# A change to a kernel

A Trainium2 kernel in raw Bass. Each change is traced through the code before it is run; then its result is given, and at the end why.

## The inputs

The reference program's inputs, by name, type and shape:

~~~text
x: float32 [8, 192, 48, 48]
L0_conv_in_proj_w: float32 [768, 192]
L0_conv_conv_w: float32 [384, 1, 3, 3]
L0_conv_conv_b: float32 [384]
L0_conv_x_proj_w: float32 [4, 44, 384]
L0_conv_dt_w: float32 [4, 384, 12]
L0_conv_dt_b: float32 [4, 384]
L0_conv_A_logs: float32 [1536, 16]
L0_conv_Ds: float32 [1536]
L0_conv_ln_w: float32 [384]
L0_conv_ln_b: float32 [384]
L0_conv_out_proj_w: float32 [192, 384]
L1_conv_w_qkv: float32 [576, 192]
L1_conv_b_qkv: float32 [576]
L1_conv_w_dw: float32 [576, 1, 3, 3]
L1_conv_b_dw: float32 [576]
L1_conv_w_proj: float32 [192, 192]
L1_conv_b_proj: float32 [192]
L1_conv_temperature: float32 [4, 1, 1]
~~~

## The kernel

This version passes the check below. Parts that the changes do not touch are left out, as marked.

~~~python
from contextlib import ExitStack
import numpy as np
import concourse.bass as bass
from concourse import mybir
F32 = mybir.dt.float32
BF16 = mybir.dt.bfloat16
ALU = mybir.AluOpType
ACT = mybir.ActivationFunctionType
ds = bass.ds
NB, C, H, W = 8, 192, 48, 48
L = H * W
CP = 96
CT = C // CP
DI = 384
J = DI // 128
K, N, R = 4, 16, 12
CH = 8 * W
NC = L // CH
HP = H + 2
PAD = HP * HP
JC = J * CH
HEADS, HD = 4, 48
PAIRS = HEADS // 2
MT = L // 128
QC = 2 * CH
QT = 6
GN_OPS = 21
LN65536 = 16.0 * float(np.log(2.0))
U = 0
DTS = U + 2 * J * L
DT0 = (64, 0, 96, 32)
ROWS = 4
ROWB = DTS + L
ROWC = ROWB + 2 * ROWS * CH
Y = ROWC + 2 * ROWS * CH
XS = Y + J * L
NH = 4
DEL, DU, HC, DBU, HB = (XS + i * JC for i in (0, 2, 4, 6, 10))
SCAN_END = HB + NH * JC
STG = Y
POOL_N = (1, 4, 6, 9, 12, 14)
DVE_N = tuple(i for i in range(N) if i not in POOL_N)
NP, ND = len(POOL_N), len(DVE_N)
Z = J * L
SQ = 0
XN0 = Y + J * L
PADS = PAD + 4
V = 0
XP2 = V + PAIRS * L
XN1 = XP2 + 3 * PADS
AREA = SCAN_END
X = AREA - CT * L
VT = X - MT * PAIRS * 128
KZ = VT - HEADS * L
Q = KZ - PAIRS * L
PB = Q - 4 * QC
XPAD = J * L
XF = XPAD + PADS + 8
WCUR = XF + CT * L
KS = XN1 + CT * L
# ... lines 61 to 63 left out
def build(nc, t, out):
    ctx = ExitStack()
    with ctx:
        def sb(name, shape, dt=F32):
            return ctx.enter_context(nc.sbuf_tensor(name, shape, dt))
        def sem(name):
            return ctx.enter_context(nc.semaphore(name))
# ... lines 71 to 76 left out
        d_sum = sb("d_sum", [128, J, 2])
# ... lines 78 to 91 left out
        b_pr = sb("b_pr", [CP, CT])
        t_q = sb("t_q", [128, PAIRS])
        t_all = sb("t_all", [128, HEADS])
        t_neg = sb("t_neg", [128, HEADS])
        hones = sb("hones", [128, 128])
        hind = sb("hind", [128, 2])
        ssel = sb("ssel", [128, 2])
        eps5 = sb("eps5", [128, 1])
        ntiny = sb("ntiny", [128, 1])
        stiny = sb("stiny", [128, 1])
        ones = sb("ones", [128, 1])
        ln_shift = sb("ln_shift", [128, 1])
        zeros = sb("zeros", [128, J])
        rows = nc.dram_tensor("bc_rows", (2, 4 * N, L), F32, kind="Internal").ap()
        hst = sb("hst", [128, N, J])
        gst = sb("gst", [CP, CT, 6, 6])
        gmv = sb("gmv", [CP, CT, 2])
        gdm = sb("gdm", [CP, CT])
        gd2 = sb("gd2", [CP, CT])
        gq = sb("gq", [CP, CT])
        gmean = sb("gmean", [CP, CT])
        glog = sb("glog", [CP, CT])
        grs = sb("grs", [CP, 2, CT])
        gnb = sb("gnb", [CP, 2, CT])
        area = sb("area", [128, AREA])
        ps = ctx.enter_context(nc.psum_tensor("ps", [128, 8, 512], F32))
        def ar(off, n, p0=0, p1=128):
            return area[p0:p1, off:off + n]
# ... lines 120 to 128 left out
        hb = ar(HB, NH * JC).rearrange("p (b j l) -> p b j l", b=NH, j=J)
# ... lines 130 to 150 left out
        consts = sem("consts")
        prepared = sem("prepared")
# ... lines 153 to 175 left out
        scan = sem("scan")
        dbus = sem("dbus")
        carry = sem("carry")
# ... lines 179 to 231 left out
        def alone(e):
            e.sem_inc(passed, 1)
        def barrier(e, b, i):
            alone(e)
            e.drain().then_inc(phase, 1)
            e.wait_ge(phase, b * 16 + 4 * (i + 1))
        def wait_stored(e, b):
            e.wait_ge(stored, b * 16 + 16)
        def wait_conv(e, b, j):
            e.wait_ge(conv, b * 54 + (18 * j + 18))
        def wait_cv2(e, b, i):
            e.wait_ge(cv2, b * 108 + (18 * i + 18))
        def snap(e, v):
            return v if isinstance(v, int) else e.snap(v)
        def conv_taps(e, base, i, done, src, dst, w, bias):
            base = snap(e, base + 18 * i)
            acc = dst.rearrange("p (h w) -> p h w", h=H)
            for tap in range(9):
                dy, dx = divmod(tap, 3)
                for half in range(2):
                    r = H // 2 * half
                    a, x = acc[:, r:r + H // 2], src[:, r + dy:r + dy + H // 2, dx:dx + W]
                    if tap == 0:
                        e.tensor_scalar(a, x, w[:, i, 0:1], bias[:, i:i + 1], ALU.mult, ALU.add).then_inc(done, 1)
                    else:
                        e.wait_ge(done, base + (2 * tap - 1 + half))
                        e.scalar_tensor_tensor(out=a, in0=x, scalar=w[:, i, tap:tap + 1], in1=a,
                                               op0=ALU.mult, op1=ALU.add).then_inc(done, 1)
        def conv_qkv(e, b, i):
            p, kind = divmod(i, 3)
            e.wait_ge(qk_ev, b * 36 + (6 * i + 6 + 2))
            conv_taps(e, b * 108, i, cv2, xp2[i % 3], (v_v[:, p], q_v[:, p], kz[:, 2 * p])[kind], w_dw, b_dw)
        def copy_vt(e, b, p, g):
            n = (min(4 * g + 4, MT) - 4 * g) * 128
            e.wait_ge(vt_mm, b * 10 + (5 * p + g + 1))
            e.activation(vt[:, p, 4 * g:min(4 * g + 4, MT)],
                         ps[:, 3 + g % 2, 0:n].rearrange("p (m c) -> p m c", c=128), ACT.Copy).then_inc(vt_ev, 1)
        def column_copy(e, b, j):
            wait_conv(e, b, J - 1)
            e.wait_ge(gel, b * 3 + (j + 1))
            return u_v[:, 1, j].rearrange("p (w h) -> p w h", w=W), u_v[:, 0, j].rearrange("p (h w) -> p w h", h=H)
        def walk(e, body):
            for k in range(K):
                last, nxt = ((k - 1, NC - 1) if k else None), ((k + 1, 0) if k < K - 1 else None)
                body(k, 0, 0, last, (k, 1))
                with e.Fori(0, 2) as cc:
                    c = e.snap(2 * cc)
                    body(k, c + 1, 1, (k, c), (k, c + 2))
                    body(k, c + 2, 0, (k, c + 1), (k, c + 3))
                body(k, NC - 1, 1, (k, NC - 2), nxt)
        def pos(k, c):
            return c * CH if k < 2 else (NC - 1) * CH - c * CH
        def rev(ap, k):
            return ap if k < 2 else ap[:, ::-1]
        ps3 = ps[:, 2:5, 0:CH]
        def y_chunk(k, c):
            if k % 2 == 0:
                return y_v[:, :, ds(pos(k, c), CH)]
            return y_v.rearrange("p j (h w) -> p j w h", h=H)[:, :, ds(c * 8 if k < 2 else (NC - 1) * 8 - c * 8, 8), :]
        def y_psum(k):
            p = ps[:, 5:8, 0:CH]
            return p if k % 2 == 0 else p.rearrange("p j (w h) -> p j w h", w=8)
        @block.sync
        def _(e):
            for dst, src in loads:
                e.dma_start(dst, src).then_inc(consts, 16)
            e.dma_start(xf, t["x"][0:1].rearrange("o (t p) l -> p (o t) l", p=CP)).then_inc(x_in, 16)
            def row_group(g, k, c, q, first, dst, landed):
                alone(e)
                e.dma_start(dst[:, q % 2], rows[k % 2:k % 2 + 1, 2 * N * (k // 2) + first + ROWS * q:
                                               2 * N * (k // 2) + first + ROWS * (q + 1), ds(pos(k, c), CH)]
                            .broadcast_to([128, ROWS, CH])).then_inc(landed[q % 2], 16)
            def b_group(g, k, c, q):
                e.wait_ge(dbus, g * 16 + (ROWS * q + ROWS))
                row_group(g, k, c, q, 0, row_b, b_in)
            def c_group(g, k, c, q):
                before = ROWS * ((q + 2) % 4) + ROWS
                e.wait_ge(hcp, g * NP + (NP * (q // 2) + sum(n < before for n in POOL_N)))
                alone(e)
                e.wait_ge(c_ps, g * ND + (ND * (q // 2) + sum(n < before for n in DVE_N)))
                row_group(g, k, c, q, N, row_c, c_in)
            def scan_rows(b):
                for o in range(2):
                    e.wait_ge(xp_dv, b * 12 + (6 * o + 8))
                    alone(e)
                    e.dma_start(rows[o], stage[:, o]).then_inc(rows_out[o], 16)
                e.wait_ge(rows_out[0], b * 16 + 16)
                alone(e)
                e.wait_ge(phase, b * 16 + 4)
                alone(e)
                b_group(e.snap(b * 24), 0, 0, 0)
                def body(k, c, par, last, nxt):
                    g = e.snap(b * 24 + (c + k * NC))
                    for q in range(4):
                        if q < 3:
                            b_group(g, k, c, q + 1)
                        elif nxt:
                            if nxt[0] != k and nxt[0] == 1:
                                e.wait_ge(rows_out[1], b * 16 + 16)
                                alone(e)
                            b_group(g + 1, *nxt, 0)
                        c_group(g, k, c, q)
                walk(e, body)
            def image(b, nxt):
                scan_rows(b)
                e.wait_ge(phase, b * 16 + 8)
                e.dma_start(x_v, t["x"][ds(b, 1)].rearrange("o (t p) l -> p (o t) l", p=CP)).then_inc(x_in, 16)
                wait_cv2(e, b, QT - 1)
                e.dma_start(xf, t["x"][ds(nxt, 1)].rearrange("o (t p) l -> p (o t) l", p=CP)).then_inc(x_in, 16)
                e.wait_ge(x2s, b * 12 + 16)
                e.dma_start(out[ds(b, 1)].rearrange("o (t p) l -> p (o t) l", p=CP), x_v).then_inc(stored, 16)
            with e.Fori(0, NB - 1) as b:
                image(b, b + 1)
                alone(e)
            image(NB - 1, NB - 1)
            e.wait_ge(stored, (NB + 1) * 16)
        @block.tensor
        def _(e):
            e.wait_ge(consts, 16 * len(loads))
            e.wait_ge(prepared, 13)
            def group_sum(b, q, step):
                e.wait_ge(gn_v, (b * 2 + q) * GN_OPS + (14 + 4 * step))
                e.matmul(ps[0:CP, 5, 8 * step:8 * step + CT], gmat[:], (gq[:], gmv[:, :, 0])[step == 0],
                         start=True, stop=True).then_inc(gn_p, 1)
            def in_proj_tile(n):
                e.wait_ge(w_st, n + 1)
                for q in range(3):
                    for s in range(2):
                        for k in range(CT):
                            m = e.matmul(ps[:, 2 * q + s, 0:CH], w_cur[:, k], xf[:, k, (2 * q + s) * CH:(2 * q + s + 1) * CH],
                                         start=k == 0, stop=k == CT - 1)
                    m.then_inc(in_mm, 1)
# ... lines 364 to 370 left out
            def front(b):
                for o in range(2):
                    e.wait_ge(gel if o == 0 else uwh, b * 3 + 3)
                    alone(e)
                    with e.Fori(0, 3) as cc:
                        for s in range(2):
                            e.wait_ge(xp_ev, b * 12 + cc * 2 + (6 * o + s + 1))
                            e.wait_ge(xp_dv, b * 12 + cc * 2 + (6 * o + s + 1))
                            for j in range(J):
                                m = e.matmul(ps[:, 2 * o + s, 0:CH], w_xp[:, j, o],
                                             u_v[:, o, j, ds(cc * 2 * CH + s * CH, CH)], start=j == 0, stop=j == J - 1)
                            m.then_inc(xp_mm, 1)
            def scan_phase(b):
                def delta_tile(k, c, j, bank=0):
                    e.matmul(ps[:, bank, 0:CH], w_dt[:, k, j * 128:(j + 1) * 128], dts[:, ds(pos(k, c), CH)],
                             start=True, stop=True).then_inc(dp_mm, 1)
                for j in range(J):
                    delta_tile(0, 0, j, 2 + j)
                def body(k, c, par, last, nxt):
                    g = e.snap(b * 24 + (c + k * NC))
                    g16, g3 = e.snap(g * 16), e.snap(g * 3)
                    gp, gd = e.snap(g * NP), e.snap(g * ND)
                    for i in range(N):
                        if i in POOL_N:
                            e.wait_ge(hcp, gp + (NP + POOL_N.index(i) + 1))
                            prod = hb[:, i % NH]
                        else:
                            e.wait_ge(hcs, gd + (1 + DVE_N.index(i) + 1))
                            prod = hc[:, DVE_N.index(i) % 2]
                        if i == 0:
                            e.wait_ge(yev, g + 1)
                        for j in range(J):
                            m = e.matmul(ps[:, 5 + j, 0:CH], ident[:], prod[:, j], start=i == 0, stop=i == N - 1)
                        m.then_inc(ysum, 1)
                        if nxt and i in (0, 2, 4):
                            e.wait_ge(dp_rd, g3 + (3 + i // 2))
                            delta_tile(*nxt, i // 2)
                        if i in (8, 10, 12):
                            j = (i - 8) // 2
                            if k == 0:
                                e.matmul(ps[:, 5 + j, 0:CH], d_diag[:, j], u_v[:, 0, j, ds(pos(k, c), CH)],
                                         start=False, stop=False)
                            else:
                                e.matmul(y_psum(k)[:, j], ident[:], y_chunk(k, c)[:, j], start=False, stop=False)
                walk(e, body)
            def back(b):
                alone(e)
                with e.Fori(0, 3) as cc:
                    for s in range(2):
                        e.wait_ge(cen, b * 6 + cc * 2 + (s + 1))
                        for j in range(J):
                            m = e.matmul(ps[:, 6 + s, 0:CH], mean_m[:], y_v[:, j, ds(cc * 2 * CH + s * CH, CH)],
                                         start=j == 0, stop=j == J - 1)
                        m.then_inc(mu_mm, 1)
                with e.Fori(0, 3) as cc:
                    for s in range(2):
                        e.wait_ge(sqs, b * 6 + cc * 2 + (s + 1))
                        e.wait_ge(nrm, b * 18 + cc * 6 + (3 * s + 3))
                        for j in range(J):
                            m = e.matmul(ps[:, s, 0:CH], mean_m[:], sq_v[:, j, ds(cc * 2 * CH + s * CH, CH)],
                                         start=j == 0, stop=j == J - 1)
                        m.then_inc(var_mm, 1)
                e.wait_ge(xnz, b * 2 + 2)
                e.wait_ge(cen, b * 6 + 8)
                alone(e)
                with e.Fori(0, 3) as cc:
                    for s in range(2):
                        for j in range(J):
                            e.wait_ge(z_ge, b * 18 + cc * 6 + (3 * s + j + 1))
                            for k in range(CT):
                                m = e.matmul(ps[:, 2 + 3 * s + j, 0:CH], w_in[:, k, DI + j * 128:DI + (j + 1) * 128],
                                             xn0[:, k, ds(cc * 2 * CH + s * CH, CH)], start=k == 0, stop=k == CT - 1)
                            m.then_inc(z_mm, 1)
                e.wait_ge(z_ge, b * 18 + 24)
                alone(e)
                with e.Fori(0, 3) as cc:
                    for s in range(2):
                        e.wait_ge(gate, b * 18 + cc * 6 + (3 * s + 3))
                        for h in range(CT):
                            e.wait_ge(x1s, b * 12 + cc * 4 + (2 * s + h + 1))
                            for j in range(J):
                                m = e.matmul(ps[0:CP, 2 * s + h, 0:CH], w_out[:, j, h * CP:(h + 1) * CP],
                                             y_v[:, j, ds(cc * 2 * CH + s * CH, CH)], start=j == 0, stop=j == J - 1)
                            m.then_inc(o_mm, 1)
# ... lines 455 to 459 left out
                def qkv(i):
                    with e.Fori(0, 3) as cc:
                        for s in range(2):
                            e.wait_ge(qk_ev, b * 36 + cc * 2 + (6 * i + s + 1))
                            for k in range(CT):
                                m = e.matmul(ps[:, 6 + s, 0:CH], w_qkv[:, k, i * 128:(i + 1) * 128],
                                             xn1[:, k, ds(cc * 2 * CH + s * CH, CH)], start=k == 0, stop=k == CT - 1)
                            m.then_inc(qk_mm, 1)
                def transpose_v(p, g):
                    if g >= 2:
                        e.wait_ge(vt_ev, b * 10 + (5 * p + g - 1))
                    for m in range(4 * g, min(4 * g + 4, MT)):
                        i = e.matmul(ps[:, 3 + g % 2, (m % 4) * 128:(m % 4) * 128 + 128],
                                     v_v[:, p, m * 128:(m + 1) * 128], ident[:], start=True, stop=True)
                    i.then_inc(vt_mm, 1)
                def q_norm(p, c):
                    if c == 0:
                        e.wait_ge(qsq, b * 4 + 2 * p + 1)
                    if c >= 2:
                        e.wait_ge(n_ac, b * 36 + (18 * p + 3 * c - 3))
                    e.matmul(ps[:, c % 2, 0:CH], hones[:], sqq[p][:, c * CH:(c + 1) * CH],
                             start=True, stop=True).then_inc(n_mm, 1)
                def k_norms(p):
                    e.wait_ge(qsq, b * 4 + 2 * p + 2)
                    for m in range(MT):
                        i = e.matmul(ps[:, 2, 2 * m:2 * m + 2], sqk[p][:, m * 128:(m + 1) * 128], hind[:],
                                     start=True, stop=True)
                    i.then_inc(n_mm, 1)
                def row_sums(p):
                    e.wait_ge(o_ev, b * 6 + (3 * p + 3 + 1))
                    for m in range(MT):
                        i = e.matmul(ps[:, 6 - 5 * p, 2 * m:2 * m + 2], q_v[:, p, m * 128:(m + 1) * 128], ssel[:],
                                     start=True, stop=True)
                    i.then_inc(r_mm, 1)
                def spread_inverses(p):
                    e.wait_ge(r_v, b * 4 + (2 * p + 2))
                    for g in range(5):
                        q = 5 * p + g
                        if g >= 2:
                            e.wait_ge(on, b * 10 + (q - 1))
                        for m in range(4 * g, min(4 * g + 4, MT)):
                            i = e.matmul(ps[:, 6 - 4 * p + g % 2, (m % 4) * 128:(m % 4) * 128 + 128],
                                         spread[:, p, m], ident[:], start=True, stop=True)
                        i.then_inc(r_mm, 1)
# ... lines 504 to 541 left out
                        def scores(w):
                            m, h = divmod(w, 2)
                            e.wait_ge(ex, base + (w + 1))
                            if p == 1 and w < 3:
                                e.wait_ge(in_ev, b * 9 + c * 3 + (3 * J + 1 + w))
                            for s in range(2):
                                i = e.matmul(ps[:, 2 * (w % 3) + s, 0:CH], kz[:, 2 * p + h, m * 128:(m + 1) * 128],
                                             q_v[:, p, ds(c * QC + s * CH, CH)], start=True, stop=True)
                            i.then_inc(s_mm, 1)
                        def values(w):
                            m, h = divmod(w, 2)
                            e.wait_ge(ex, base + (w + 4))
                            if w == 0:
                                e.wait_ge(o_ev, turn + 1)
                            for s in range(2):
                                i = e.matmul(ps[64 * h:64 * h + 64, 6 + s, 0:CH], vt[:, p, m, 64 * h:64 * h + 64],
                                             pb[:, w % 4, s * CH:(s + 1) * CH], start=m == 0, stop=m == MT - 1)
                            i.then_inc(pv, 1)
# ... lines 560 to 583 left out
                        wait_stored(e, b)
                        alone(e)
                    f(b)
                    barrier(e, b, i)
        @block.vector
        def _(e):
            e.memset(ones[:], 1.0).then_inc(prepared, 1)
            e.memset(eps5[:], 1e-5).then_inc(prepared, 1)
            e.memset(ntiny[:], -1e-24).then_inc(prepared, 1)
            e.memset(stiny[:], 65536e-24).then_inc(prepared, 1)
            e.memset(ln_shift[:], 0.5 * LN65536).then_inc(prepared, 1)
            e.wait_ge(consts, 16 * len(loads))
            e.memset(zeros[:], 0.0).then_inc(prepared, 1)
            e.scalar_tensor_tensor(out=t_neg[:], in0=t_all[:], scalar=-1.0, in1=t_all[:],
                                   op0=ALU.mult, op1=ALU.min).then_inc(prepared, 1)
            e.tensor_tensor(d_sum[:], d_skip[:, :, 0:2], d_skip[:, :, 2:4], ALU.add).then_inc(prepared, 1)
            e.wait_ge(prepared, 8)
            e.tensor_tensor(d_sum[:, :, 0], d_sum[:, :, 0], d_sum[:, :, 1], ALU.add).then_inc(prepared, 1)
            e.wait_ge(prepared, 9)
            for j in range(J):
                e.tensor_scalar(d_diag[:, j], ident[:], d_sum[:, j, 0:1], None, ALU.mult).then_inc(prepared, 1)
            e.wait_ge(exp_a, 1)
            e.tensor_scalar(a_neg[:], a_neg[:], -1.0, None, ALU.mult).then_inc(prepared, 1)
            for s, v in ((xp_dv, 2), (scan, 3), (hcs, 1), (yev, 1), (cen, 2), (x1s, 4), (x2s, 4), (nrm, 6), (stored, 16)):
                e.sem_inc(s, v)
            e.wait_ge(prepared, 13)
            def channel_stats(x):
                for k in range(CT):
                    for i in range(6):
                        e.bn_stats(gst[:, k, i], x[:, k, i * CH:(i + 1) * CH]).then_inc(gn_v, 1)
            def groupnorm(b, q, x, xn, between=lambda: None):
                g = snap(e, (b * 2 + q) * GN_OPS)
                e.wait_ge(gn_v, g + 12)
                alone(e)
                for k in range(CT):
                    e.bn_aggr(gmv[:, k], gst[:, k].rearrange("p a c -> p (a c)")).then_inc(gn_v, 1)
                e.wait_ge(gn_v, g + 14)
                e.wait_ge(gn_p, b * 4 + (2 * q + 1))
                e.tensor_tensor(gdm[:], gmv[:, :, 0], ps[0:CP, 5, 0:CT], ALU.subtract).then_inc(gn_v, 1)
                e.tensor_copy(gmean[:], ps[0:CP, 5, 0:CT]).then_inc(gn_v, 1)
                e.wait_ge(gn_v, g + 16)
                e.tensor_tensor(gd2[:], gdm[:], gdm[:], ALU.mult).then_inc(gn_v, 1)
                e.wait_ge(gn_v, g + 17)
                e.tensor_tensor(gq[:], gd2[:], gmv[:, :, 1], ALU.add).then_inc(gn_v, 1)
                between()
                e.wait_ge(gn_a, b * 4 + (2 * q + 2))
                e.scalar_tensor_tensor(out=gnb[:, q], in0=gmean[:], scalar=-1.0, in1=grs[:, q],
                                       op0=ALU.mult, op1=ALU.mult).then_inc(gn_v, 1)
                e.wait_ge(gn_v, g + 19)
                for k in range(CT):
                    e.tensor_scalar(xn[:, k], x[:, k], grs[:, q, k:k + 1], gnb[:, q, k:k + 1],
                                    ALU.mult, ALU.add).then_inc(gn_v, 1)
            def conv_tiles(b):
                e.wait_ge(pad0, b + 1)
                for j in range(J):
                    e.wait_ge(in_ev, b * 9 + (3 * j + 3))
                    conv_taps(e, b * 54, j, conv, xpad, u_v[:, 0, j], w_cv, b_cv)
# ... lines 641 to 644 left out
            def front(b):
                o, u = column_copy(e, b, 0)
                e.tensor_copy(o, u).then_inc(uwh, 1)
                for o in range(2):
                    alone(e)
                    with e.Fori(0, 3) as cc:
                        for s in range(2):
                            m = e.snap(b * 12 + cc * 2 + (6 * o + s))
                            e.wait_ge(xp_mm, m + 1)
                            e.tensor_copy(stage[:, o, ds(cc * 2 * CH + s * CH, CH)],
                                          ps[0:4 * N, 2 * o + s, 0:CH]).then_inc(xp_dv, 1)
            def scan_phase(b):
                def delta(g, par):
                    e.wait_ge(dp_a, g * 9 + 9)
                    e.scalar_tensor_tensor(out=dlt[:, par], in0=dlt[:, par], scalar=0.0, in1=du[:, par],
                                           op0=ALU.max, op1=ALU.add).then_inc(dp_v, 1)
                delta(e.snap(b * 24), 0)
                def body(k, c, par, last, nxt):
                    g = e.snap(b * 24 + (c + k * NC))
                    g16, g48, gd = e.snap(g * 16), e.snap(g * 48), e.snap(g * ND)
                    for i in range(N):
                        e.wait_ge(dbus, g16 + (8 + i + 1))
                        e.wait_ge(carry, g16 + (i + 1))
                        e.wait_ge(carry, g16 + (i + 13))
                        if (i - NH) % N in POOL_N:
                            e.wait_ge(ysum, g16 + (N + i - NH + 1))
                        for j in range(J):
                            e.wait_ge(da, g48 + (3 * i + j + 1))
                            e.tensor_tensor_scan(rev(hb[:, i % NH, j], k), rev(ps[:, 2 + j, 0:CH], k),
                                                 rev(dbu[:, i % NH, j], k), hst[:, i, j:j + 1],
                                                 ALU.mult, ALU.add).then_inc(scan, 1)
                        if i == 0 and last:
                            times_c(g - 1, N - 1)
                        if i >= 1:
                            times_c(g, i - 1)
                        if nxt and i == 11:
                            delta(g + 1, 1 - par)
                def times_c(g, i):
                    if i in POOL_N:
                        return
                    d = DVE_N.index(i)
                    n = DVE_N[d - 2] - (N if d < 2 else 0)
                    e.wait_ge(scan, g * 48 + (3 + 3 * i + 3))
                    e.wait_ge(c_ps, g * ND + (ND + d + 1))
                    e.wait_ge(ysum, g * 16 + (N + n + 1))
                    e.tensor_tensor(hc[:, d % 2], hb[:, i % NH], ps[:, 1:2, 0:CH].broadcast_to([128, J, CH]),
                                    ALU.mult).then_inc(hcs, 1)
                walk(e, body)
                times_c(e.snap(b * 24 + 23), N - 1)
            def back(b):
                alone(e)
                with e.Fori(0, 3) as cc:
                    for s in range(2):
                        o = y_v[:, :, ds(cc * 2 * CH + s * CH, CH)]
                        e.wait_ge(mu_mm, b * 6 + cc * 2 + (s + 1))
                        e.tensor_tensor(o, o, ps[:, 6 + s:7 + s, 0:CH].broadcast_to([128, J, CH]),
                                        ALU.subtract).then_inc(cen, 1)
                e.wait_ge(cen, b * 6 + 8)
                alone(e)
                with e.Fori(0, 3) as cc:
                    for s in range(2):
                        e.wait_ge(rsd, b * 12 + cc * 4 + (2 * s + 2))
                        for j in range(J):
                            o = y_v[:, j, ds(cc * 2 * CH + s * CH, CH)]
                            e.scalar_tensor_tensor(out=o, in0=o, scalar=ln_w[:, j:j + 1], in1=ps[:, s, 0:CH],
                                                   op0=ALU.mult, op1=ALU.mult).then_inc(nrm, 1)
                e.wait_ge(nrm, b * 18 + 24)
                alone(e)
                with e.Fori(0, 3) as cc:
                    for s in range(2):
                        for j in range(J):
                            o = y_v[:, j, ds(cc * 2 * CH + s * CH, CH)]
                            e.wait_ge(z_ge, b * 18 + cc * 6 + (3 * s + j + 7))
                            e.scalar_tensor_tensor(out=o, in0=o, scalar=ln_b[:, j:j + 1],
                                                   in1=z_v[:, j, ds(cc * 2 * CH + s * CH, CH)],
                                                   op0=ALU.add, op1=ALU.mult).then_inc(gate, 1)
                e.wait_ge(x_in, b * 32 + 32)
                alone(e)
                with e.Fori(0, 3) as cc:
                    for s in range(2):
                        for h in range(CT):
                            xo = x_v[:, h, ds(cc * 2 * CH + s * CH, CH)]
                            e.wait_ge(o_mm, b * 12 + cc * 4 + (2 * s + h + 1))
                            e.tensor_tensor(xo, xo, ps[0:CP, 2 * s + h, 0:CH], ALU.add).then_inc(x1s, 1)
                        for h in range(CT):
                            e.wait_ge(x1s, b * 12 + cc * 4 + (2 * s + h + 5))
                            e.bn_stats(gst[:, h, ds(cc * 2 + s, 1)].rearrange("p a c -> p (a c)"),
                                       x_v[:, h, ds(cc * 2 * CH + s * CH, CH)]).then_inc(gn_v, 1)
            def attention(b):
                groupnorm(b, 1, x_v, xn1)
                e.wait_ge(kclr, b + 1)
                def scale_q(p):
                    e.wait_ge(n_ac, b * 36 + (18 * p + 18))
                    wait_cv2(e, b, 3 * p + 1)
                    e.scalar_tensor_tensor(out=q_v[:, p], in0=q_v[:, p], scalar=t_q[:, p:p + 1], in1=sqq[p],
                                           op0=ALU.mult, op1=ALU.mult).then_inc(qn, 1)
                def invert_sums(p):
                    e.wait_ge(r_mm, b * 12 + (6 * p + 1))
                    e.reciprocal(kn[:, p], ps[:, 6 - 5 * p, 0:2 * MT]).then_inc(r_v, 1)
                    e.wait_ge(r_v, b * 4 + (2 * p + 1))
                    e.tensor_copy(spread[:, p].rearrange("p m (h c) -> p (m h) c", h=2),
                                  kn[:, p].rearrange("p (m c) -> p m c", c=1).broadcast_to([128, 2 * MT, 64]))\
                        .then_inc(r_v, 1)
                def divide(p):
                    for g in range(5):
                        n = (min(4 * g + 4, MT) - 4 * g) * 128
                        o = q_v[:, p, g * 512:g * 512 + n]
                        e.wait_ge(r_mm, b * 12 + (6 * p + g + 2))
                        e.tensor_tensor(o, o, ps[:, 6 - 4 * p + g % 2, 0:n], ALU.mult).then_inc(on, 1)
                def newton_k(p):
                    n = e.snap(b * 8 + 4 * p)
                    e.wait_ge(k_ac, b * 6 + (3 * p + 3))
                    e.tensor_tensor(kr, ksc[:, p], ksc[:, p], ALU.mult).then_inc(k_v, 1)
                    e.wait_ge(k_v, n + 1)
                    e.scalar_tensor_tensor(out=kr, in0=kn[:, p], scalar=1e-24, in1=kr,
                                           op0=ALU.add, op1=ALU.mult).then_inc(k_v, 1)
                    e.wait_ge(k_v, n + 2)
                    e.tensor_scalar(kr, kr, -0.5, 1.5, ALU.mult, ALU.add).then_inc(k_v, 1)
                    e.wait_ge(k_v, n + 3)
                    e.tensor_tensor(ksc[:, p], ksc[:, p], kr, ALU.mult).then_inc(k_v, 1)
                for i in range(3):
                    conv_qkv(e, b, i)
                wait_cv2(e, b, 2)
                e.wait_ge(vt_mm, b * 10 + 5)
                e.wait_ge(n_mm, b * 14 + 1)
                e.tensor_tensor(sqk[0], kz[:, 0], kz[:, 0], ALU.mult).then_inc(qsq, 1)
                scale_q(0)
                newton_k(0)
                for i in range(3, 6):
                    conv_qkv(e, b, i)
                    if i > 3:
                        wait_cv2(e, b, i)
                        a, sq = (q_v[:, 1], sqq[1]) if i == 4 else (kz[:, 2], sqk[1])
                        e.tensor_tensor(sq, a, a, ALU.mult).then_inc(qsq, 1)
                e.wait_ge(x_in, b * 32 + 48)
                channel_stats(xf)
# ... lines 781 to 787 left out
                divide(1)
                for c in range(NC):
                    for h in range(CT):
                        xo = x_v[:, h, c * CH:(c + 1) * CH]
                        e.wait_ge(p_mm, b * 12 + (2 * c + h + 1))
                        e.scalar_tensor_tensor(out=xo, in0=ps[0:CP, 4 + 2 * (c % 2) + h, 0:CH], scalar=b_pr[:, h:h + 1],
                                               in1=xo, op0=ALU.add, op1=ALU.add).then_inc(x2s, 1)
            with e.Fori(0, NB) as b:
                for i, f in enumerate((front, scan_phase, back, attention)):
                    if i == 1:
                        wait_stored(e, b)
                        alone(e)
                    f(b)
                    barrier(e, b, i)
        @block.scalar
        def _(e):
            e.wait_ge(consts, 16 * len(loads))
            e.activation(a_neg[:], a_neg[:], ACT.Exp).then_inc(exp_a, 1)
            for s, v in ((z_ge, 6), (qk_ev, 2), (ex, 3), (o_ev, 1), (xp_ev, 2), (c_ps, ND)):
                e.sem_inc(s, v)
            e.wait_ge(prepared, 13)
            def group_std(b, q):
                e.wait_ge(gn_p, b * 4 + (2 * q + 2))
                e.activation(glog[:], ps[0:CP, 5, 8:8 + CT], ACT.Ln, bias=eps5[0:CP]).then_inc(gn_a, 1)
                e.wait_ge(gn_a, b * 4 + (2 * q + 1))
                e.activation(grs[:, q], glog[:], ACT.Exp, scale=-0.5).then_inc(gn_a, 1)
            def pad_tile(n):
                for q in range(3):
                    e.wait_ge(in_mm, n * 3 + (q + 1))
                    e.activation(xpad[:, 16 * q + 1:16 * q + 17, 1:1 + W].rearrange("p (a h) w -> p a h w", a=2),
                                 ps[:, 2 * q:2 * q + 2, 0:CH].rearrange("p a (h w) -> p a h w", w=W),
                                 ACT.Copy).then_inc(in_ev, 1)
            e.preload_act_table_set("natural_log_exp_and_others")
            group_std(0, 0)
# ... lines 822 to 825 left out
            def front(b):
# ... lines 827 to 831 left out
                o, u = column_copy(e, b, 2)
                e.activation(o, u, ACT.Copy).then_inc(uwh, 1)
                for o in range(2):
                    with e.Fori(0, 3) as cc:
                        for s in range(2):
# ... lines 837 to 839 left out
                            e.activation(dts[64 - 64 * o:128 - 64 * o, ds(at, CH)], ps[64:128, q, 0:CH],
                                         ACT.Copy).then_inc(xp_ev, 1)
            def scan_phase(b):
                def softplus(g, par, k, op, j, bank=0):
                    x, y = dlt[:, par, j], du[:, par, j]
                    if op == "x":
                        e.wait_ge(dp_mm, g * 3 + (j + 1))
                        e.activation(x, ps[:, bank, 0:CH], ACT.Identity, bias=b_dt[:, j, k:k + 1]).then_inc(dp_rd, 1)
                    elif op == "abs":
                        e.wait_ge(dp_rd, g * 3 + (j + 1))
                        e.activation(y, x, ACT.Abs).then_inc(dp_a, 1)
                    elif op == "exp":
                        e.wait_ge(dp_a, g * 9 + (j + 1))
                        e.activation(y, y, ACT.Exp, scale=-1.0).then_inc(dp_a, 1)
                    else:
                        e.wait_ge(dp_a, g * 9 + (j + 4))
                        e.activation(y, y, ACT.Ln, bias=1.0).then_inc(dp_a, 1)
                when = {3: (("x", 0),), 4: (("abs", 0),), 5: (("x", 1),), 6: (("abs", 1),), 7: (("x", 2),),
                        8: (("abs", 2), ("exp", 0)), 9: (("exp", 1), ("exp", 2)), 10: (("ln", 0), ("ln", 1)),
                        11: (("ln", 2),)}
                def hold_state(k, c, i):
                    src = zeros[:] if isinstance(c, int) and c == NC - 1 else hb[:, i % NH, :, CH - 1 if k < 2 else 0]
                    e.activation(hst[:, i], src, ACT.Copy).then_inc(carry, 1)
                def c_copy(g, i):
                    if i in POOL_N:
                        return
                    d = DVE_N.index(i)
                    q = i // ROWS
                    e.wait_ge(c_in[q % 2], g * 32 + (16 * (q // 2) + 16))
                    e.wait_ge(hcs, g * ND + (d + 1))
                    e.activation(ps[:, 1, 0:CH], row_c[:, q % 2, i % ROWS], ACT.Copy).then_inc(c_ps, 1)
                def store_y(k, c, n):
                    e.wait_ge(ysum, n + N)
                    e.activation(y_chunk(k, c), y_psum(k), ACT.Copy).then_inc(yev, 1)
                alone(e)
                e.preload_act_table_set("natural_log_exp_and_others")
# ... lines 876 to 879 left out
                for o in range(2):
                    e.wait_ge(rows_out[o], b * 16 + 16)
                def body(k, c, par, last, nxt):
                    g = e.snap(b * 24 + (c + k * NC))
                    g16, g48 = e.snap(g * 16), e.snap(g * 48)
                    e.wait_ge(dp_v, g + 1)
                    for i in range(N):
                        for j in range(J):
                            e.wait_ge(scan, g48 + (3 * i + j + 1))
                            e.activation(ps[:, 2 + j, 0:CH], dlt[:, par, j], ACT.Exp,
                                         scale=a_neg[:, j, k, i:i + 1]).then_inc(da, 1)
                        if i == 0 and last:
                            hold_state(*last, N - 1)
                            c_copy(g - 1, N - 1)
                        if i >= 1:
                            hold_state(k, c, i - 1)
                            c_copy(g, i - 1)
                        if i == 2 and last:
                            store_y(*last, g16)
                        if nxt and i == 4:
                            e.wait_ge(dbus, g16 + 8)
                        if nxt:
                            for op, j in when.get(i, ()):
                                softplus(g + 1, 1 - par, nxt[0], op, j)
                walk(e, body)
                e.wait_ge(scan, b * 1152 + (1152 + 3))
                hold_state(K - 1, NC - 1, N - 1)
                c_copy(e.snap(b * 24 + 23), N - 1)
                store_y(K - 1, NC - 1, b * 384 + 384)
            def back(b):
                with e.Fori(0, 3) as cc:
                    for s in range(2):
                        e.wait_ge(cen, b * 6 + cc * 2 + (s + 3))
                        e.activation(sq_v[:, :, ds(cc * 2 * CH + s * CH, CH)], y_v[:, :, ds(cc * 2 * CH + s * CH, CH)],
                                     ACT.Square).then_inc(sqs, 1)
                with e.Fori(0, 3) as cc:
                    for s in range(2):
                        e.wait_ge(var_mm, b * 6 + cc * 2 + (s + 1))
                        e.activation(ps[:, s, 0:CH], ps[:, s, 0:CH], ACT.Ln, bias=eps5[:]).then_inc(rsd, 1)
                        e.wait_ge(rsd, b * 12 + cc * 4 + (2 * s + 1))
                        e.activation(ps[:, s, 0:CH], ps[:, s, 0:CH], ACT.Exp, scale=-0.5).then_inc(rsd, 1)
                e.preload_act_table_set("gelu_and_others")
                with e.Fori(0, 3) as cc:
                    for s in range(2):
                        for j in range(J):
                            e.wait_ge(z_mm, b * 18 + cc * 6 + (3 * s + j + 1))
                            e.activation(z_v[:, j, ds(cc * 2 * CH + s * CH, CH)], ps[:, 2 + 3 * s + j, 0:CH],
                                         ACT.Gelu).then_inc(z_ge, 1)
                e.preload_act_table_set("natural_log_exp_and_others")
            def attention(b):
                group_std(b, 1)
                def pad_qkv(i):
                    if i >= 3:
                        wait_cv2(e, b, i - 3)
                    alone(e)
                    with e.Fori(0, 3) as cc:
                        for s in range(2):
                            e.wait_ge(qk_mm, b * 36 + cc * 2 + (6 * i + s + 1))
                            e.activation(xp2[i % 3][:, ds(cc * 16 + (8 * s + 1), 8), 1:1 + W],
                                         ps[:, 6 + s, 0:CH].rearrange("p (h w) -> p h w", w=W),
                                         ACT.Identity, bias=b_qkv[:, i:i + 1]).then_inc(qk_ev, 1)
                def root(x, y, z, w, done, n):
                    e.activation(y, x, ACT.Relu, bias=ntiny[:]).then_inc(done, 1)
                    e.wait_ge(done, n + 1)
                    e.activation(z, y, ACT.Ln, scale=65536.0, bias=stiny[:]).then_inc(done, 1)
                    e.wait_ge(done, n + 2)
                    e.activation(w, z, ACT.Exp, scale=-0.5, bias=ln_shift[:]).then_inc(done, 1)
                def q_norm(p, c):
                    e.wait_ge(n_mm, b * 14 + (7 * p + c + 1))
                    s = ps[:, c % 2, 0:CH]
                    root(s, s, s, sqq[p][:, c * CH:(c + 1) * CH], n_ac,
                         b * 36 + (18 * p + 3 * c))
                def k_norms(p):
                    e.wait_ge(n_mm, b * 14 + (7 * p + 7))
                    root(ps[:, 2, 0:2 * MT], kn[:, p], ksc[:, p], ksc[:, p], k_ac, b * 6 + 3 * p)
                for p in range(PAIRS):
# ... lines 956 to 978 left out
                    with e.Fori(0, 3) as c:
# ... lines 980 to 992 left out
                        e.activation(q_v[:, p, ds(c * QC, QC)].rearrange("p (s l) -> p s l", s=2),
                                     ps[:, 6:8, 0:CH], ACT.Copy).then_inc(o_ev, 1)
            with e.Fori(0, NB) as b:
                for i, f in enumerate((front, scan_phase, back, attention)):
                    if i == 1:
                        wait_stored(e, b)
                        alone(e)
                    f(b)
                    barrier(e, b, i)
        @block.gpsimd
        def _(e):
            e.memset(hst[:], 0.0).then_inc(carry, 16)
            for s, v in ((dbus, 8), (ysum, N), (pv, 4), (hcp, NP)):
                e.sem_inc(s, v)
            e.wait_ge(prepared, 13)
            def clear_border(v):
                e.memset(v[..., 0:1, :], 0.0)
                e.memset(v[..., HP - 1:HP, :], 0.0)
                e.memset(v[..., 1:HP - 1, 0:1], 0.0)
                return e.memset(v[..., 1:HP - 1, HP - 1:HP], 0.0)
            def stage_weights(j):
                e.tensor_tensor(w_cur, w_in[:, :, j * 128:(j + 1) * 128],
                                ones[0:CP, 0:1, None].broadcast_to([CP, CT, 128]), ALU.mult).then_inc(w_st, 1)
            def next_conv(b):
                alone(e)
                clear_border(xpad).then_inc(pad0, 1)
                for j in range(1, J):
                    e.wait_ge(in_ev, b * 9 + 3 * j)
                    stage_weights(j)
            stage_weights(0)
            next_conv(0)
            def front(b):
                o, u = column_copy(e, b, 1)
                e.tensor_tensor(o, u, ones[:, 0:1, None].broadcast_to([128, W, H]), ALU.mult).then_inc(uwh, 1)
            def scan_phase(b):
                def delta_u(g, par, k, c):
                    e.wait_ge(dp_v, g + 1)
                    e.tensor_tensor(du[:, par], dlt[:, par], u_v[:, k % 2, :, ds(pos(k, c), CH)], ALU.mult)\
                        .then_inc(dp_u, 1)
                g0 = e.snap(b * 24)
                delta_u(g0, 0, 0, 0)
                e.wait_ge(dp_u, g0 + 1)
                def delta_u_b(g, i, par):
                    q = i // ROWS
                    e.wait_ge(b_in[q % 2], g * 32 + (16 * (q // 2) + 16))
                    e.tensor_tensor(dbu[:, i % NH], du[:, par],
                                    row_b[:, q % 2, i % ROWS:i % ROWS + 1].broadcast_to([128, J, CH]),
                                    ALU.mult).then_inc(dbus, 1)
                def times_c(g, i):
                    q = i // ROWS
                    e.wait_ge(c_in[q % 2], g * 32 + (16 * (q // 2) + 16))
                    e.wait_ge(scan, g * 48 + (3 + 3 * i + 3))
                    e.wait_ge(carry, g * 16 + (N + i + 1))
                    e.tensor_tensor(hb[:, i % NH], hb[:, i % NH],
                                    row_c[:, q % 2, i % ROWS:i % ROWS + 1].broadcast_to([128, J, CH]),
                                    ALU.mult).then_inc(hcp, 1)
                for i in range(3):
                    delta_u_b(g0, i, 0)
                def body(k, c, par, last, nxt):
                    g = e.snap(b * 24 + (c + k * NC))
                    for i in range(N):
                        if i < N - 3 or nxt:
                            if i == N - 3:
                                e.wait_ge(dp_u, g + 2)
                            e.wait_ge(scan, g * 48 + (3 * i + 3))
                            if i < N - 3:
                                delta_u_b(g, i + 3, par)
                            else:
                                delta_u_b(g + 1, i + 3 - N, 1 - par)
                        if i in POOL_N:
                            times_c(g, i)
                        if nxt and i == 12:
                            delta_u(g + 1, 1 - par, *nxt)
                walk(e, body)
            def back(b):
                e.wait_ge(x_in, b * 32 + 32)
                alone(e)
                for k in range(CT):
                    e.tensor_scalar(xn0[:, k], x_v[:, k], grs[:, 0, k:k + 1], gnb[:, 0, k:k + 1],
                                    ALU.mult, ALU.add).then_inc(xnz, 1)
            def attention(b):
                alone(e)
# ... lines 1075 to 1080 left out
                for p in range(PAIRS):
                    wait_cv2(e, b, 3 * p + 2)
                    e.tensor_tensor(kz[64:128, 2 * p + 1], kz[64:128, 2 * p], ones[64:128, :].broadcast_to([64, L]),
                                    ALU.mult).then_inc(kzs, 1)
                    e.wait_ge(kzs, b * 4 + (2 * p + 1))
                    e.wait_ge(qsq, b * 4 + (2 * p + 2))
# ... lines 1087 to 1104 left out
    def col(a):
        return np.ascontiguousarray(np.moveaxis(a.reshape(J, 128, *a.shape[1:]), 0, 1))
    def heads(a, fill=0.0):
        o = np.full((QT * 128,) + a.shape[1:], fill, f)
        for s in range(3):
            for h in range(HEADS):
                at = ((h // 2) * 3 + (1, 2, 0)[s]) * 128 + 64 * (h % 2)
                o[at:at + HD] = a[s * C + h * HD:s * C + (h + 1) * HD]
        return o
# ... lines 1114 to 1155 left out
def kernel(**inputs):
# ... lines 1157 to 1160 left out
    for name, a in layouts({k: np.asarray(v) for k, v in inputs.items()}).items():
        a = np.ascontiguousarray(a)
        arrays[f"in_{name}"] = a
        t[name] = nc.dram_tensor(f"in_{name}", a.shape, F32, kind="ExternalInput").ap()
    out = nc.dram_tensor("out", (NB, C, L), F32, kind="ExternalOutput").ap()
# ... lines 1166 to 1169 left out
~~~

## The check

Each version is built for the chip and then run in the instruction-level simulator with its race detector on. The run must end, and the outputs must be finite and agree with the reference within bounds. A version can fail by a data race, a semaphore race, a deadlock, NaN or inf, wrong values, a read of memory that it has not written, or a refusal by the build. The simulator fills memory that was never written with NaN and refuses most reads of bytes that still belong to an earlier tile.

## Change 1, to the kernel above

~~~diff
--- before.py
+++ after.py
@@ -101,7 +101,6 @@
         stiny = sb("stiny", [128, 1])
         ones = sb("ones", [128, 1])
         ln_shift = sb("ln_shift", [128, 1])
-        zeros = sb("zeros", [128, J])
         rows = nc.dram_tensor("bc_rows", (2, 4 * N, L), F32, kind="Internal").ap()
         hst = sb("hst", [128, N, J])
         gst = sb("gst", [CP, CT, 6, 6])
@@ -348,7 +347,7 @@
         @block.tensor
         def _(e):
             e.wait_ge(consts, 16 * len(loads))
-            e.wait_ge(prepared, 13)
+            e.wait_ge(prepared, 12)
             def group_sum(b, q, step):
                 e.wait_ge(gn_v, (b * 2 + q) * GN_OPS + (14 + 4 * step))
                 e.matmul(ps[0:CP, 5, 8 * step:8 * step + CT], gmat[:], (gq[:], gmv[:, :, 0])[step == 0],
@@ -593,20 +592,19 @@
             e.memset(stiny[:], 65536e-24).then_inc(prepared, 1)
             e.memset(ln_shift[:], 0.5 * LN65536).then_inc(prepared, 1)
             e.wait_ge(consts, 16 * len(loads))
-            e.memset(zeros[:], 0.0).then_inc(prepared, 1)
             e.scalar_tensor_tensor(out=t_neg[:], in0=t_all[:], scalar=-1.0, in1=t_all[:],
                                    op0=ALU.mult, op1=ALU.min).then_inc(prepared, 1)
             e.tensor_tensor(d_sum[:], d_skip[:, :, 0:2], d_skip[:, :, 2:4], ALU.add).then_inc(prepared, 1)
+            e.wait_ge(prepared, 7)
+            e.tensor_tensor(d_sum[:, :, 0], d_sum[:, :, 0], d_sum[:, :, 1], ALU.add).then_inc(prepared, 1)
             e.wait_ge(prepared, 8)
-            e.tensor_tensor(d_sum[:, :, 0], d_sum[:, :, 0], d_sum[:, :, 1], ALU.add).then_inc(prepared, 1)
-            e.wait_ge(prepared, 9)
             for j in range(J):
                 e.tensor_scalar(d_diag[:, j], ident[:], d_sum[:, j, 0:1], None, ALU.mult).then_inc(prepared, 1)
             e.wait_ge(exp_a, 1)
             e.tensor_scalar(a_neg[:], a_neg[:], -1.0, None, ALU.mult).then_inc(prepared, 1)
             for s, v in ((xp_dv, 2), (scan, 3), (hcs, 1), (yev, 1), (cen, 2), (x1s, 4), (x2s, 4), (nrm, 6), (stored, 16)):
                 e.sem_inc(s, v)
-            e.wait_ge(prepared, 13)
+            e.wait_ge(prepared, 12)
             def channel_stats(x):
                 for k in range(CT):
                     for i in range(6):
@@ -805,7 +803,7 @@
             e.activation(a_neg[:], a_neg[:], ACT.Exp).then_inc(exp_a, 1)
             for s, v in ((z_ge, 6), (qk_ev, 2), (ex, 3), (o_ev, 1), (xp_ev, 2), (c_ps, ND)):
                 e.sem_inc(s, v)
-            e.wait_ge(prepared, 13)
+            e.wait_ge(prepared, 12)
             def group_std(b, q):
                 e.wait_ge(gn_p, b * 4 + (2 * q + 2))
                 e.activation(glog[:], ps[0:CP, 5, 8:8 + CT], ACT.Ln, bias=eps5[0:CP]).then_inc(gn_a, 1)
@@ -857,9 +855,6 @@
                 when = {3: (("x", 0),), 4: (("abs", 0),), 5: (("x", 1),), 6: (("abs", 1),), 7: (("x", 2),),
                         8: (("abs", 2), ("exp", 0)), 9: (("exp", 1), ("exp", 2)), 10: (("ln", 0), ("ln", 1)),
                         11: (("ln", 2),)}
-                def hold_state(k, c, i):
-                    src = zeros[:] if isinstance(c, int) and c == NC - 1 else hb[:, i % NH, :, CH - 1 if k < 2 else 0]
-                    e.activation(hst[:, i], src, ACT.Copy).then_inc(carry, 1)
                 def c_copy(g, i):
                     if i in POOL_N:
                         return
@@ -889,10 +884,8 @@
                             e.activation(ps[:, 2 + j, 0:CH], dlt[:, par, j], ACT.Exp,
                                          scale=a_neg[:, j, k, i:i + 1]).then_inc(da, 1)
                         if i == 0 and last:
-                            hold_state(*last, N - 1)
                             c_copy(g - 1, N - 1)
                         if i >= 1:
-                            hold_state(k, c, i - 1)
                             c_copy(g, i - 1)
                         if i == 2 and last:
                             store_y(*last, g16)
@@ -902,8 +895,6 @@
                             for op, j in when.get(i, ()):
                                 softplus(g + 1, 1 - par, nxt[0], op, j)
                 walk(e, body)
-                e.wait_ge(scan, b * 1152 + (1152 + 3))
-                hold_state(K - 1, NC - 1, N - 1)
                 c_copy(e.snap(b * 24 + 23), N - 1)
                 store_y(K - 1, NC - 1, b * 384 + 384)
             def back(b):
@@ -1004,7 +995,7 @@
             e.memset(hst[:], 0.0).then_inc(carry, 16)
             for s, v in ((dbus, 8), (ysum, N), (pv, 4), (hcp, NP)):
                 e.sem_inc(s, v)
-            e.wait_ge(prepared, 13)
+            e.wait_ge(prepared, 12)
             def clear_border(v):
                 e.memset(v[..., 0:1, :], 0.0)
                 e.memset(v[..., HP - 1:HP, :], 0.0)
@@ -1041,11 +1032,18 @@
                 def times_c(g, i):
                     q = i // ROWS
                     e.wait_ge(c_in[q % 2], g * 32 + (16 * (q // 2) + 16))
-                    e.wait_ge(scan, g * 48 + (3 + 3 * i + 3))
                     e.wait_ge(carry, g * 16 + (N + i + 1))
                     e.tensor_tensor(hb[:, i % NH], hb[:, i % NH],
                                     row_c[:, q % 2, i % ROWS:i % ROWS + 1].broadcast_to([128, J, CH]),
                                     ALU.mult).then_inc(hcp, 1)
+                def hold_state(g, c, k, i):
+                    e.wait_ge(scan, g * 48 + (3 + 3 * i + 3))
+                    if isinstance(c, int) and c == NC - 1:
+                        alone(e)
+                        e.memset(hst[:, i], 0.0).then_inc(carry, 1)
+                    else:
+                        e.tensor_tensor(hst[:, i], hb[:, i % NH, :, CH - 1 if k < 2 else 0], ones[:].broadcast_to([128, J]),
+                                        ALU.mult).then_inc(carry, 1)
                 for i in range(3):
                     delta_u_b(g0, i, 0)
                 def body(k, c, par, last, nxt):
@@ -1059,6 +1057,7 @@
                                 delta_u_b(g, i + 3, par)
                             else:
                                 delta_u_b(g + 1, i + 3 - N, 1 - par)
+                        hold_state(g, c, k, i)
                         if i in POOL_N:
                             times_c(g, i)
                         if nxt and i == 12:
~~~

### Trace

1. The hunks in order:
 - `zeros`, a [128, J] SBUF tensor, is removed.
 - Tensor's `prepared` wait goes from 13 to 12.
 - Vector loses `memset(zeros)`. Its inner waits go from 8 and 9 to 7 and 8, and its final wait from 13 to 12.
 - Scalar's and Pool's `prepared` waits go to 12.
 - Scalar's `hold_state` is removed at its three call sites, with the tail `e.wait_ge(scan, b * 1152 + (1152 + 3))`.
 - Pool's `times_c` drops its `scan` wait.
 - Pool gains `hold_state(g, c, k, i)`. It writes `hst[:, i]`, reads `hb[:, i % NH]` and `ones`, waits on `scan` and increments `carry`. It is called for every i before `times_c`.

2. Count `prepared`. Five memsets give 5, `t_neg` gives 6 and the first `d_sum` add gives 7. `wait_ge(prepared, 7)` therefore covers the first add before the second reads it. The second add makes 8, and `wait_ge(prepared, 8)` guards the diagonals. Three `d_diag` ops make 11 and `a_neg` makes 12. All four printed waits are 12, so every producer is covered. The printed lines hold no other use of `zeros`.

3. Does the new function zero the same states? NC = 2304 / 384 = 6. `walk` calls body with int 0, with `c + 1` and `c + 2` built from a snapped loop value, and with int 5. The old code took zeros for `(k-1, NC-1)` at i = 15, for i = 0..14 of chunk 5, and once at the tail for K-1. The new code memsets `hst[:, i]` to zero for all sixteen i of every chunk 5, the last included. Otherwise it takes column `CH - 1 if k < 2 else 0`, the end of the scan direction given by `rev`. The values match, since multiplying by `ones` is an exact copy.

4. Count `carry`. `e.memset(hst[:], 0.0).then_inc(carry, 16)` starts it at 16. Hold (g, i) brings it to 16 + 16g + i + 1.
 - Vector's first wait is `g16 + (i + 1)`. For g = 1, i = 0 it is 17, which is hold (0, 0), the state needed.
 - Vector's second wait is `g16 + (i + 13)`. For g = 0, i = 3 it is 16, already met. For g = 0, i = 4 it is 17, hold (0, 0), so slot 0 of `hb` has been read before scan 4 overwrites it. For g = 1, i = 0 it is 29, hold (0, 12), again slot 0.
 - For the last, g = 191, i = 15, it is 3084, hold (191, 11), slot 3.
 Every increment of `carry` now comes from Pool, so no second engine can meet these waits.

5. Is each hold after its own scan? `scan` is pre-incremented by 3 and has three increments per i, so scan (g, i) is complete at 3 + 48g + 3i + 3. `hold_state` waits exactly that. At g = 0, i = 0 it waits 6, and all three j have finished reading the old `hst[:, 0]` and writing `hb` slot 0. Overwriting `hst` and reading `hb` are both ordered. The initial memset of `hst` is also ordered before, since scan 0 waited on `carry` at 13.

6. Does the wait removed from Pool's `times_c` leave `hb` exposed? `hold_state(g, c, k, i)` precedes it in Pool's stream with the same threshold. Then `e.wait_ge(carry, g * 16 + (N + i + 1))` requires that very hold to be complete. For g = 0, i = 1 it is 18, hold (0, 1). Its read of the column has ended before the in-place multiply, so Pool's eight cores cannot overlap here either. In the memset branch the `scan` wait is followed by `alone`, the memset and the `carry` wait, so the scan still precedes `times_c`.

7. Pool now blocks on scan i at every i, where for non-POOL_N i it needed only scan i-1. Can this close a cycle?
 - Scan i needs `dbus` at `g16 + (8 + i + 1)`, that is delta_u_b i. The loop issues delta_u_b i + 3 before hold i, and the first three are issued ahead of `walk`.
 - Scan i needs hold i-4, and for slots multiplied by Pool `ysum` of i-4. The hold comes from an earlier Pool trip; `ysum` comes from Tensor, whose product i-4 waits for the `hcp` of an earlier Pool trip.
 - `da` for i waits only for scan i-1.
 - Vector must pass times_c(i-2), which needs `c_ps` from Scalar at step i-1 and an earlier `ysum`. Neither asks for a later Pool trip.

8. Test the same question at the special points.
 - At i = 11 Vector issues `delta(g + 1, ...)` before scan 12. Pool's hold 12 needs scan 12, and `delta_u` after it waits for a `dp_v` already in Vector's earlier stream.
 - At i = 13 Pool waits `dp_u` at g + 2, its own op at i = 12.
 - Scalar's x(2) at i = 7 needs Tensor's tile issued at i = 4, after `hcp` for product 4. Pool needs scan 4 and row groups for that. Scan 4 came before Scalar reached exp 7, which itself waits for scan 6.
 - Vector can meanwhile finish scan 7, whose `da` is already issued.
 No loop forms there.

9. Row DMAs next. Group q = 2 of C waits `hcp` at 6g + 7, which is times_c(g, 1), and `c_ps` through n = 3. The next B group 0 waits `dbus` at 16g + 20, twelve deltas, the last issued at Pool trip 8 and needing scan 7 and hold 7. times_c(9) needs only C group 2, which is issued before that B group. times_c(12) needs C group 3, issued right after it. Every requirement points to an earlier trip, and deadlock is not found.

10. What did Scalar's removed waits and increments order besides `hst`?
 - Scalar's exp into banks 2 to 4 still has its own `scan` wait per j.
 - `c_copy` writes bank 1 after `hcs` at g * ND + d + 1; with the pre-increment of 1 this is the previous reader's end. It reads `row_c` after `c_in`.
 - `store_y` waits `ysum`.
 - Scalar's write of `du` waits `dbus` at `g16 + 8`, all products of the previous chunk.
 - Vector got Scalar's results through `da`, `dp_a` and `c_ps`, and Pool got them through `dp_v`. None leaned on `carry`.
 - At the tail, c_copy(23, 15) touches no scan output. The image-end `barrier` drains each compute engine and waits for all four.

11. Are the new operands legal? `hst`, `hb` and `ones` are all SBUF, so the Trainium skill's ban on GpSimd touching PSUM (PSUM page) is not met. `hst[:, i]` is [128, J], the `hb` column with its stride is [128, J], and `ones[:].broadcast_to([128, J])` matches. `ones` is written by Vector before its first increment of `prepared`, and Pool waits for 12. The Trainium skill's GPSIMD page warns about reading partitions another core wrote. Here each core reads and writes its own partitions, and `carry` is waited for as well.

12. Could increments of `carry` from hold i and hold i + 1 swap? Each of the eight cores works through instructions in order and an instruction completes only when all eight have finished, so the earlier hold cannot complete after the later. Hold i + 1 also waits for a further scan. This closes.

13. Lines are left out in front, attention, scan_phase and others, and nothing is assumed of them. No fault stands. The riskiest new access is Pool's in-place multiply of `hb` right after its own column read, closed by `e.wait_ge(carry, g * 16 + (N + i + 1))`. Next is the overwrite of `hst`, closed by the `scan` wait in `hold_state`. The forecast is that this version passes.

Verdict before the run: it passes the check (chance of passing: 91 in 100).

### Result

The version passed the check.

## Why change 1 passed

A near version failed with a data race:

~~~text
RaceCondition: Single-core race (core 0)
WRITE(hst) without proper synchronization with prior op WRITE(hst) which is Pool instruction #5, but this WRITE is only synchronized with Pool instructions through #4.
Prior Instruction I-21087 :  PL Memset out=[dt.float32@hst_set:[[48, 128], [1, 48]]] mode=Const constant=0  update:S[carry]+=16
Current Instruction I-6868 : DVE Memset wait:S[consts]>=400 out=[dt.float32@hst_set:[[48, 128], [1, 48]]] mode=Const constant=0  update:S[prepared]++1
~~~

From that version to this one:

~~~diff
--- before.py
+++ after.py
@@ -348,5 +348,5 @@
         def _(e):
             e.wait_ge(consts, 16 * len(loads))
-            e.wait_ge(prepared, 13)
+            e.wait_ge(prepared, 12)
             def group_sum(b, q, step):
                 e.wait_ge(gn_v, (b * 2 + q) * GN_OPS + (14 + 4 * step))
@@ -593,11 +593,10 @@
             e.memset(ln_shift[:], 0.5 * LN65536).then_inc(prepared, 1)
             e.wait_ge(consts, 16 * len(loads))
-            e.memset(hst[:], 0.0).then_inc(prepared, 1)
             e.scalar_tensor_tensor(out=t_neg[:], in0=t_all[:], scalar=-1.0, in1=t_all[:],
                                    op0=ALU.mult, op1=ALU.min).then_inc(prepared, 1)
             e.tensor_tensor(d_sum[:], d_skip[:, :, 0:2], d_skip[:, :, 2:4], ALU.add).then_inc(prepared, 1)
+            e.wait_ge(prepared, 7)
+            e.tensor_tensor(d_sum[:, :, 0], d_sum[:, :, 0], d_sum[:, :, 1], ALU.add).then_inc(prepared, 1)
             e.wait_ge(prepared, 8)
-            e.tensor_tensor(d_sum[:, :, 0], d_sum[:, :, 0], d_sum[:, :, 1], ALU.add).then_inc(prepared, 1)
-            e.wait_ge(prepared, 9)
             for j in range(J):
                 e.tensor_scalar(d_diag[:, j], ident[:], d_sum[:, j, 0:1], None, ALU.mult).then_inc(prepared, 1)
@@ -606,5 +605,5 @@
             for s, v in ((xp_dv, 2), (scan, 3), (hcs, 1), (yev, 1), (cen, 2), (x1s, 4), (x2s, 4), (nrm, 6), (stored, 16)):
                 e.sem_inc(s, v)
-            e.wait_ge(prepared, 13)
+            e.wait_ge(prepared, 12)
             def channel_stats(x):
                 for k in range(CT):
@@ -805,5 +804,5 @@
             for s, v in ((z_ge, 6), (qk_ev, 2), (ex, 3), (o_ev, 1), (xp_ev, 2), (c_ps, ND)):
                 e.sem_inc(s, v)
-            e.wait_ge(prepared, 13)
+            e.wait_ge(prepared, 12)
             def group_std(b, q):
                 e.wait_ge(gn_p, b * 4 + (2 * q + 2))
@@ -997,5 +996,5 @@
             for s, v in ((dbus, 8), (ysum, N), (pv, 4), (hcp, NP)):
                 e.sem_inc(s, v)
-            e.wait_ge(prepared, 13)
+            e.wait_ge(prepared, 12)
             def clear_border(v):
                 e.memset(v[..., 0:1, :], 0.0)
~~~

The easiest place to break is `hst`, now written by Pool in `hold_state` and read by Vector's scans. `e.memset(hst[:], 0.0).then_inc(carry, 16)` is its only printed setup write. Vector's first scan waits `e.wait_ge(carry, g16 + (i + 13))`, which is 13 at g = 0, i = 0; only the memset's 16 can meet it. Later, hold (g, i) brings `carry` to 16 + 16g + i + 1, which is exactly the threshold of the first `carry` wait of scan (g + 1, i). The other direction is held by `e.wait_ge(scan, g * 48 + (3 + 3 * i + 3))`, so no scan still reads the state that Pool overwrites.

The near version had a second setup write, `e.memset(hst[:], 0.0).then_inc(prepared, 1)`, on Vector. Before it stood only the wait on `consts`, which no printed line ties to Pool's memset. The message names this pair: I-21087 on Pool and I-6868 on Vector. The present version has no such memset, and `prepared` counts 5 + 1 + 1 + 1 + 3 + 1 = 12.

The deciding rule, from the message: two writes of the same bytes by different engines need a semaphore between them, even when both store zero. The kernel before the change was safe because Vector's memset in that place filled `zeros`, which Pool never wrote.

On a chip. No chip run of this version is shown, and a pass in the simulator leaves that open.

The trace in hindsight. The forecast was right. Steps 4 and 5 decided it: the `carry` and `scan` thresholds order both directions on `hst`, and step 5 includes the setup memset. Step 2's count of 12 also holds. One slip: step 10 says "The image-end `barrier`", but `barrier(e, b, i)` stands inside the loop over the four functions, so it ends every phase, the scan phase included; its conclusion is unharmed. The pass settles steps 7 to 9 on deadlock in the simulator and step 6 on the in-place multiply for its race detector. Step 10's tail check leans on a barrier whose Tensor and Pool calls are partly left out, and step 13 says that lines are missing. The trace did not say that Pool's memset is the sole setup writer of `hst`, the point on which the near version failed.

To carry over. When the update of a carried state moves to another engine, list every writer of that buffer, setup memsets included, and check that a semaphore orders each against the others and against the first reader. Then recount any setup semaphore that lost a producer.
